# Attention value product reworked to a transposed, 32-wide padded head layout, with an extra PSUM evacuation and transpose, and the fp16 high-part copy moved from GpSimd to ScalarE

A Trainium2 kernel in raw Bass, reviewed for correctness before it was run.

## The reference

~~~python
import numpy as np
import jax
import jax.numpy as jnp
def _softmax(x, axis=-1):
    return jax.nn.softmax(x, axis=axis)
def _gelu(x):
    return jax.nn.gelu(x, approximate=True)
def _silu(x):
    return jax.nn.silu(x)
def _sigmoid(x):
    return jax.nn.sigmoid(x)
def _layernorm(x, axis=-1, eps=1e-05):
    m = jnp.mean(x, axis=axis, keepdims=True)
    v = jnp.var(x, axis=axis, keepdims=True)
    return (x - m) / jnp.sqrt(v + eps)
def _scatter_add(tgt, idx, src, axis=0):
    return tgt.at[idx].add(src)
def _segment_sum(src, seg, n):
    return jax.ops.segment_sum(src, seg, n)
kernel_name = 'mk_seq_preln_d1_jaxref_r8_60642f'
def setup_inputs(seed: int=0):
    np.random.seed(seed)
    _w = jnp.asarray
    def _L0_attn_setup():
        import jax, jax.numpy as jnp
        import numpy as np
        COSINE_SIM_SCALE = 8.0
        LN_EPS = 1e-05
        HEADS = 8
        def _l2norm(t, eps=1e-12):
            return t * jax.lax.rsqrt(jnp.sum(t * t, axis=-1, keepdims=True) + eps)
        key = jax.random.key(seed)
        k1, k2, k3 = jax.random.split(key, 3)
        b, n, dim = (2, 256, 128)
        inner = 64
        return {'x': jax.random.normal(k1, (b, n, dim), dtype=jnp.float32), 'ln_w': jnp.ones((dim,), dtype=jnp.float32), 'ln_b': jnp.zeros((dim,), dtype=jnp.float32), 'w_qkv': jax.random.normal(k2, (dim, 3 * inner), dtype=jnp.float32) * 0.02, 'w_out': jax.random.normal(k3, (inner, dim), dtype=jnp.float32) * 0.02}
    _L0_attn_in = _L0_attn_setup()
    def _L0_ffn_setup():
        import jax, jax.numpy as jnp
        import numpy as np
        D, H, O, E, TOPK = (128, 512, 128, 8, 2)
        B, S = (4, 128)
        key = jax.random.key(seed)
        ks = jax.random.split(key, 12)
        std = 0.02
        return {'hidden_states': jax.random.normal(ks[0], (B, S, D), dtype=jnp.float32), 'norm_weight': jnp.ones((D,), dtype=jnp.float32), 'router_w': jax.random.normal(ks[1], (E, D), dtype=jnp.float32) * std, 'sw1': jax.random.normal(ks[2], (D, H), dtype=jnp.float32) * (1.0 / np.sqrt(D)), 'sb1': jnp.zeros((H,), dtype=jnp.float32), 'sw2': jax.random.normal(ks[3], (H, O), dtype=jnp.float32) * (1.0 / np.sqrt(H)), 'sb2': jnp.zeros((O,), dtype=jnp.float32), 'ew1': jax.random.normal(ks[4], (E, D, H), dtype=jnp.float32) * (1.0 / np.sqrt(D)), 'eb1': jnp.zeros((E, H), dtype=jnp.float32), 'ew2': jax.random.normal(ks[5], (E, H, O), dtype=jnp.float32) * (1.0 / np.sqrt(H)), 'eb2': jnp.zeros((E, O), dtype=jnp.float32)}
    _L0_ffn_in = _L0_ffn_setup()
    _d = {'L0_attn_x': _L0_attn_in['x'], 'L0_attn_ln_w': _L0_attn_in['ln_w'], 'L0_attn_ln_b': _L0_attn_in['ln_b'], 'L0_attn_w_qkv': _L0_attn_in['w_qkv'], 'L0_attn_w_out': _L0_attn_in['w_out'], 'L0_ffn_norm_weight': _L0_ffn_in['norm_weight'], 'L0_ffn_router_w': _L0_ffn_in['router_w'], 'L0_ffn_sw1': _L0_ffn_in['sw1'], 'L0_ffn_sb1': _L0_ffn_in['sb1'], 'L0_ffn_sw2': _L0_ffn_in['sw2'], 'L0_ffn_sb2': _L0_ffn_in['sb2'], 'L0_ffn_ew1': _L0_ffn_in['ew1'], 'L0_ffn_eb1': _L0_ffn_in['eb1'], 'L0_ffn_ew2': _L0_ffn_in['ew2'], 'L0_ffn_eb2': _L0_ffn_in['eb2']}
    _x0 = _d['L0_attn_x']
    _d['L0_attn_x'] = jax.random.normal(jax.random.fold_in(jax.random.key(seed), 1), (32, 256, 128), dtype=_x0.dtype)
    del _x0
    return _d
def reference(L0_attn_x, L0_attn_ln_w, L0_attn_ln_b, L0_attn_w_qkv, L0_attn_w_out, L0_ffn_norm_weight, L0_ffn_router_w, L0_ffn_sw1, L0_ffn_sb1, L0_ffn_sw2, L0_ffn_sb2, L0_ffn_ew1, L0_ffn_eb1, L0_ffn_ew2, L0_ffn_eb2):
    def _L0_attn_ref(x, ln_w, ln_b, w_qkv, w_out):
        import jax, jax.numpy as jnp
        import numpy as np
        COSINE_SIM_SCALE = 8.0
        LN_EPS = 1e-05
        HEADS = 8
        def _l2norm(t, eps=1e-12):
            return t * jax.lax.rsqrt(jnp.sum(t * t, axis=-1, keepdims=True) + eps)
        b, n, dim = x.shape
        h = HEADS
        mu = jnp.mean(x, axis=-1, keepdims=True)
        var = jnp.mean(jnp.square(x - mu), axis=-1, keepdims=True)
        xn = (x - mu) * jax.lax.rsqrt(var + LN_EPS) * ln_w + ln_b
        qkv = xn @ w_qkv
        q, k, v = jnp.split(qkv, 3, axis=-1)
        def to_heads(t):
            return t.reshape(b, n, h, -1).transpose(0, 2, 1, 3)
        q, k, v = map(to_heads, (q, k, v))
        q = _l2norm(q)
        k = _l2norm(k)
        sim = jnp.einsum('bhid,bhjd->bhij', q, k) * COSINE_SIM_SCALE
        causal_mask = jnp.tril(jnp.ones((n, n), dtype=bool))
        sim = jnp.where(causal_mask, sim, jnp.finfo(sim.dtype).min)
        attn = jax.nn.softmax(sim, axis=-1)
        o = jnp.einsum('bhij,bhjd->bhid', attn, v)
        o = o.transpose(0, 2, 1, 3).reshape(b, n, -1)
        return o @ w_out
    def _L0_ffn_ref(hidden_states, norm_weight, router_w, sw1, sb1, sw2, sb2, ew1, eb1, ew2, eb2):
        import jax, jax.numpy as jnp
        import numpy as np
        D, H, O, E, TOPK = (128, 512, 128, 8, 2)
        B, S = (4, 128)
        b, s, d = hidden_states.shape
        var = jnp.mean(jnp.square(hidden_states), axis=-1, keepdims=True)
        normed = hidden_states * jax.lax.rsqrt(var + 1e-08) * norm_weight
        shared = jnp.maximum(normed @ sw1 + sb1, 0.0) @ sw2 + sb2
        flat = normed.reshape(-1, d)
        T = flat.shape[0]
        probs = jax.nn.sigmoid(flat @ router_w.T)
        scores, idx = jax.lax.top_k(probs, TOPK)
        w = scores / (jnp.sum(scores, axis=-1, keepdims=True) + 1e-06)
        comb = jnp.zeros((T, E), dtype=flat.dtype)
        comb = comb.at[jnp.arange(T)[:, None], idx].add(w)
        h = jnp.maximum(jnp.einsum('td,edh->teh', flat, ew1) + eb1[None, :, :], 0.0)
        eo = jnp.einsum('teh,eho->teo', h, ew2) + eb2[None, :, :]
        routed = jnp.einsum('teo,te->to', eo, comb)
        return shared + routed.reshape(b, s, -1)
    x = L0_attn_x
    x = x + _L0_attn_ref(_layernorm(x, axis=-1), L0_attn_ln_w, L0_attn_ln_b, L0_attn_w_qkv, L0_attn_w_out)
    x = x + _L0_ffn_ref(_layernorm(x, axis=-1), L0_ffn_norm_weight, L0_ffn_router_w, L0_ffn_sw1, L0_ffn_sb1, L0_ffn_sw2, L0_ffn_sb2, L0_ffn_ew1, L0_ffn_eb1, L0_ffn_ew2, L0_ffn_eb2)
    return x
_drawn_inputs = setup_inputs
def setup_inputs(seed=0):
    import zlib
    import numpy as np
    out = dict(_drawn_inputs(seed))
    spreads = {'L0_attn_ln_w': (1.0, 0.2),
     'L0_attn_ln_b': (0.0, 0.277),
     'L0_ffn_norm_weight': (1.0, 0.2),
     'L0_ffn_sb1': (0.0, 0.1),
     'L0_ffn_sb2': (0.0, 0.1),
     'L0_ffn_eb1': (0.0, 0.1),
     'L0_ffn_eb2': (0.0, 0.1)}
    factors = {}
    for name, (base, spread) in spreads.items():
        noise = np.random.default_rng([zlib.crc32(name.encode()), seed]).standard_normal(out[name].shape)
        drawn = base * np.exp(spread * noise) if base else spread * noise
        out[name] = jnp.asarray(drawn.astype(out[name].dtype))
    for name, factor in factors.items():
        out[name] = (out[name] * factor).astype(out[name].dtype)
    return out
~~~

## The kernel before

This version passed the check below.

Parts that the change does not touch are left out, as marked.

~~~python
from contextlib import ExitStack
import concourse.bass as bass
from concourse import mybir
def preln_attention_moe(nc, x_in, ln_w, ln_b, w_qkv, w_out, norm_w, router_w,
                        sw1, sb1, sw2, sb2, ew1, eb1, ew2, eb2, out):
    fp32, fp16, u32, i32 = mybir.dt.float32, mybir.dt.float16, mybir.dt.uint32, mybir.dt.int32
    ALU, ACT, AX = mybir.AluOpType, mybir.ActivationFunctionType, mybir.AxisListType
    P = 128
    NSEQ, SEQ, D = x_in.shape
    TPS = SEQ // P
    NT = NSEQ * TPS
    INNER = w_out.shape[0]
    HEADS = 8
    DH = INNER // HEADS
    E, _, HC, H1 = ew1.shape
    H = HC * P
    TOPK = 2
    SIM = 8.0
    LN_EPS, RMS_EPS, L2_EPS, W_EPS = 1e-5, 1e-8, 1e-12, 1e-6
    QKS = 256.0
    PAIRS = HEADS // 2
    VW = DH + 1
    BT = 4
    BLK = BT * P
    NB = NT // BT
    TOKENS = NT * P
    REGION = TOKENS + BLK
    SPARE_ROW = E * REGION
    SLOTS = TOPK * TOKENS // BLK + E
    ctx = ExitStack()
    with ctx:
        def sb(name, shape, dt=fp32):
            return ctx.enter_context(nc.sbuf_tensor(name, shape, dt))
        def pb(name, shape, dt=fp32):
            return ctx.enter_context(nc.psum_tensor(name, shape, dt))
        def sem(name):
            return ctx.enter_context(nc.semaphore(name))
# ... lines 38 to 59 left out
        xc = sb("xc", [P, TPS, D])
        xnT = sb("xnT", [P, TPS, P])
        qksq = sb("qksq", [P, TPS, 2 * INNER])
        ss, ln_ss, qk_r = (sb(n, [P, TPS * 2 * HEADS]) for n in ("ss", "ln_ss", "qk_r"))
        qkn = sb("qkn", [P, 2, TPS * HEADS, DH])
        qk16 = sb("qk16", [P, 2, TPS * HEADS, 4, DH], fp16)
        qkT = sb("qkT", [P, 2, TPS, 2, P], fp16)
        vx = [sb(f"vx{u}", [P, TPS, HEADS, VW]) for u in range(2)]
        probs = [sb(f"probs{k}", [P, 2, 3 * P]) for k in range(PAIRS)]
        rsum = sb("rsum", [P, TPS * HEADS])
        o_sb = sb("o_sb", [P, TPS * HEADS, DH])
        oT = sb("oT", [INNER, TPS, P])
        bn_f, mv_f = sb("bn_f", [P, TPS, 6]), sb("mv_f", [P, TPS, 2])
        ln_f, rstd_f = sb("ln_f", [P, TPS]), sb("rstd_f", [P, TPS])
        z = [sb(f"z{u}", [P, TPS, D]) for u in range(2)]
        nT = [sb(f"nT{u}", [P, TPS, P]) for u in range(2)]
        el = [sb(f"el{u}", [P, TPS, E]) for u in range(2)]
        den, pr = sb("den", [P, TPS, E]), sb("pr", [P, TPS, E])
        top, topi = sb("top", [P, TPS, 8]), sb("topi", [P, TPS, 8], u32)
# ... lines 79 to 102 left out
        sent_rows = nc.dram_tensor("sent_rows", (SPARE_ROW + BLK, D), fp32).ap()
        out_rows = nc.dram_tensor("out_rows", (SLOTS, BLK, D), fp32).ap()
# ... lines 105 to 107 left out
        block = ctx.enter_context(nc.Block())
        def sems(names):
            return (sem(n) for n in names.split())
        x_loaded = [sem("x_loaded0"), sem("x_loaded1")]
        w_small, consts, const_step = sems("w_small consts const_step")
        bn_a_done, mv_a_done, ln_a_done, rstd_a_done, xc_done = sems("bn_a_done mv_a_done ln_a_done rstd_a_done xc_done")
        xT_psum, xnT_done, qkv_psum, sq_done, v_done = sems("xT_psum xnT_done qkv_psum sq_done v_done")
        ss_done, ln_ss_done, qkr_done, qkn_done, hi_done, lo_done = sems("ss_done ln_ss_done qkr_done qkn_done hi_done lo_done")
        qkT_psum, qkT_done, scores_psum, exp_done, mask_done, pv_psum = sems("qkT_psum qkT_done scores_psum exp_done mask_done pv_psum")
        rsum_done, o_done, oT_psum, oT_done, proj_psum, x2_done = sems("rsum_done o_done oT_psum oT_done proj_psum x2_done")
        bn_f_done, mv_f_done, ln_f_done, rstd_f_done, z_done = sems("bn_f_done mv_f_done ln_f_done rstd_f_done z_done")
        zT_psum, nT_done, logits_psum, el_done = sems("zT_psum nT_done logits_psum el_done")
        nT_kept = [sem("nT_kept0"), sem("nT_kept1")]
        route_step, pick_step, picks_done, rank_psum, rank_step, rows_done = sems("route_step pick_step picks_done rank_psum rank_step rows_done")
        rows_sent = [sem("rows_sent0"), sem("rows_sent1")]
        total_done, total_psum, table_step, table_done, filled = sems("total_done total_psum table_step table_done filled")
        xs_in, w1_got, w2_got, b2_got, y_out, got_in = ([sem(f"{n}{u}") for u in range(2)] for n in ("xs_in", "w1_got", "w2_got", "b2_got", "y_out", "got_in"))
        xsT_psum, xsT_done, up_psum, h_done, down_psum, y_done = sems("xsT_psum xsT_done up_psum h_done down_psum y_done")
        rows_staged, acc_step, acc_done, out_sent = sems("rows_staged acc_step acc_done out_sent")
        ROUTE_STEPS, RANK_STEPS = 6, 3
        def wait(eng, semaphore, value):
            if isinstance(value, int) and value <= 0:
                return
            eng.wait_ge(semaphore, value)
        def wait_apart(eng, semaphore, value):
            wait(eng, semaphore, value)
            if not isinstance(value, int):
                eng.nop(nofuse=True)
        LOAD, NORM, FRONT, SOFTMAX, BACK, ROUTE, SEND = range(7)
        STEPS = SEND + 1
        ROUNDS = NSEQ + STEPS - 1
        def rounds(eng, body):
            def one(seq, i):
                body(seq, [(i - k) % 2 for k in range(STEPS)])
            def peeled(i):
# ... lines 143 to 162 left out
        CONSTS = 2
        SMALL = 16 * 9
        UNITS = SLOTS + NB
        @block.sync
        def _(sp):
            small = [(lnw_sb[:, :], ln_w.unsqueeze(1)), (lnb_sb[:, :], ln_b.unsqueeze(1)), (nw_sb[:, :], norm_w.unsqueeze(1)),
                     (wqkv_sb[:, :], w_qkv), (wout_sb[:, :], w_out), (rwT_sb[:, :], router_w),
                     (sw1_sb[:, :, :], sw1[0]), (sw2_sb[:, :, :], sw2[0]), (sb2_sb[:, :], sb2.partition_broadcast(P))]
            def body(seq, par):
                s = seq[LOAD]
                if s is not None:
                    wait(sp, x_loaded[par[LOAD]], in_turn(s, par[LOAD]) - 16)
                    sp.dma_start(seq_tiles(x_all, s), x_in[bass.ds(s, 1), :, :].rearrange("s (t p) d -> p (s t) d", p=P)).then_inc(x_loaded[par[LOAD]], 16)
                if isinstance(s, int) and s == 0:
                    for dst, src in small:
                        sp.dma_start(dst, src).then_inc(w_small, 16)
                s = seq[BACK]
                if s is not None:
# ... lines 181 to 184 left out
            for e in range(E):
                row = sp.value_load(fill_row[0:1, e:e + 1], min_val=e * REGION, max_val=e * REGION + TOKENS)
                sp.dma_start(sent_rows[bass.ds(row, BLK), :].rearrange("(t p) d -> p t d", p=P), zeros[:, :, :]).then_inc(filled, 16)
            sp.dma_start(sent_rows[SPARE_ROW:SPARE_ROW + BLK, :].rearrange("(t p) d -> p t d", p=P), zeros[:, :, :]).then_inc(filled, 16)
            def load_w1(j, u, e):
                sp.dma_start(w1_in[u][:, :, :], ew1[bass.ds(e, 1), :, :, :].rearrange("e p c h -> p (e c) h")).then_inc(w1_got[u], 16)
# ... lines 191 to 223 left out
        def _(pe):
            f_bank, k_bank, o_bank, b_bank = bank[4], bank[5], bank[6], bank[7]
            def x_transposes(s):
                pe.wait_ge(xc_done, s + 1)
                wait(pe, qkn_done, s)
                wait(pe, v_done, s)
                wait(pe, rank_step, (s - 4) * RANK_STEPS + 1)
                for t in range(TPS):
                    mm = nc.tensor.transpose(f_bank[:, t * P:(t + 1) * P], xc[:, t, :], ident[:, :])
                mm.then_inc(xT_psum, 1)
            def qkv(s):
                pe.wait_ge(xnT_done, s + 1)
                for t in range(TPS):
                    mm = nc.tensor.matmul(f_bank[:, t * 3 * INNER:(t + 1) * 3 * INNER], xnT[:, t, :], wqkv_sb[:, :], start=True, stop=True)
                mm.then_inc(qkv_psum, 1)
            def qk_transposes(s):
                pe.wait_ge(hi_done, s + 1)
                pe.wait_ge(lo_done, s + 1)
                wait(pe, qkT_done, s)
                dst = k_bank[:, :].bitcast(fp16)
                for qk in range(2):
                    for t in range(TPS):
                        for g in range(2):
                            n = (qk * TPS + t) * 2 + g
                            src = qk16[:, qk, t * HEADS + 4 * g:t * HEADS + 4 * g + 4, :, :].rearrange("p h c d -> p (h c d)")
                            mm = nc.tensor.transpose(dst[:, n * P:(n + 1) * P], src, ident16[:, :])
                mm.then_inc(qkT_psum, 1)
            def scores(s, k):
                if k == 0:
                    pe.wait_ge(qkT_done, s + 1)
                wait(pe, exp_done, s * PAIRS + k - 1)
                for hh in range(2):
                    g, r = (2 * k + hh) // 4, (2 * k + hh) % 4
                    rows = slice(32 * r, 32 * r + 32)
                    dst = s_bank[k % 2][hh]
                    nc.tensor.matmul(dst[:, 0:3 * P].rearrange("p (b n) -> p b n", b=3)[:, 0:3:2, :], qkT[rows, 1, 0, g, :], qkT[rows, 0, :, g, :], start=True, stop=True)
                    mm = nc.tensor.matmul(dst[:, P:2 * P], qkT[rows, 1, 1, g, :], qkT[rows, 0, 1, g, :], start=True, stop=True)
                mm.then_inc(scores_psum, 1)
            def pv(s, u, k):
                if k == 0:
                    wait(pe, o_done, s)
                    pe.wait_ge(v_done, s + 1)
                pe.wait_ge(mask_done, s * PAIRS + k + 1)
                for hh in range(2):
                    h = 2 * k + hh
                    dst = [o_bank[:, (t * HEADS + h) * VW:(t * HEADS + h + 1) * VW] for t in range(TPS)]
                    p = probs[k]
                    nc.tensor.matmul(dst[0], p[:, hh, 0:P], vx[u][:, 0, h, :], start=True, stop=True)
                    nc.tensor.matmul(dst[1], p[:, hh, 2 * P:3 * P], vx[u][:, 0, h, :], start=True, stop=False)
                    mm = nc.tensor.matmul(dst[1], p[:, hh, P:2 * P], vx[u][:, 1, h, :], start=False, stop=True)
                mm.then_inc(pv_psum, 1)
            def o_transposes(s):
                pe.wait_ge(o_done, s + 1)
                wait_apart(pe, el_done, s)
                for t in range(TPS):
                    mm = nc.tensor.transpose(b_bank[0:INNER, t * P:(t + 1) * P], o_sb[:, t * HEADS:(t + 1) * HEADS, :].rearrange("p h d -> p (h d)"), ident[:, :])
                mm.then_inc(oT_psum, 1)
            def project(s):
                pe.wait_ge(oT_done, s + 1)
                for t in range(TPS):
                    mm = nc.tensor.matmul(b_bank[:, t * D:(t + 1) * D], oT[:, t, :], wout_sb[:, :], start=True, stop=True)
                mm.then_inc(proj_psum, 1)
            def z_transposes(s, u):
                pe.wait_ge(z_done, s + 1)
                for t in range(TPS):
                    mm = nc.tensor.transpose(b_bank[:, t * P:(t + 1) * P], z[u][:, t, :], ident[:, :])
                mm.then_inc(zT_psum, 1)
            def route(s, u):
                pe.wait_ge(nT_done, s + 1)
                for t in range(TPS):
                    mm = nc.tensor.matmul(b_bank[:, t * E:(t + 1) * E], nT[u][:, t, :], rwT_sb[:, :], start=True, stop=True)
                mm.then_inc(logits_psum, 1)
            def ranks(s, u, front):
                pe.wait_ge(picks_done, s + 1)
                if front is not None:
                    pe.wait_ge(qkn_done, front + 1)
                dst = f_bank[:, 0:TPS * E]
                nc.tensor.matmul(dst, before[:, :], picks[u][:, :, :].rearrange("p t e -> p (t e)"), start=True, stop=False)
                nc.tensor.matmul(dst, ones16[:, :], picked[u][:, :, :].rearrange("p t e -> p (t e)"), start=False, stop=True).then_inc(rank_psum, 1)
            def body(seq, par):
                f, a, b, r = seq[FRONT], seq[SOFTMAX], seq[BACK], seq[ROUTE]
                if a is not None:
                    scores(a, 0)
                if f is not None:
                    x_transposes(f)
                if a is not None:
                    scores(a, 1)
                if b is not None:
                    o_transposes(b)
                if a is not None:
                    pv(a, par[SOFTMAX], 0)
                    scores(a, 2)
                if f is not None:
# ... lines 317 to 336 left out
            pe.wait_ge(total_done, 1)
            nc.tensor.matmul(bank[4][:, 0:E], ones16[:, :], total16[:, :], start=True, stop=True).then_inc(total_psum, 1)
            def row_transposes(j, u):
                pe.wait_ge(xs_in[u], in_turn(j, u))
                wait(pe, xsT_done, j - 1)
                for t in range(BT):
                    mm = nc.tensor.transpose(bank[6 + u][:, t * P:(t + 1) * P], xs[u][:, t, :], ident[:, :])
                mm.then_inc(xsT_psum, 1)
            def up(j, w1, rows):
                for c in range(HC):
                    wait(pe, h_done, (j - 1) * HC + c + 1)
                    nc.tensor.matmul(bank[c][:, :], w1[:, c, 1:H1], rows, start=True, stop=True).then_inc(up_psum, 1)
            def down(j, u, w2):
                pe.wait_ge(h_done, (j + 1) * HC)
                wait(pe, y_done, j - 1)
                for t in range(BT):
                    for c in range(HC):
                        mm = nc.tensor.matmul(bank[4 + u][:, t * D:(t + 1) * D], hT[u][:, c, t * P:(t + 1) * P], w2[:, c, :],
                                              start=(c == 0), stop=(c == HC - 1))
                mm.then_inc(down_psum, 1)
            def expert_down(j, u):
                pe.wait_ge(w2_got[u], in_turn(j, u))
                down(j, u, w2_in[u])
            def slot(j, u, first=False, last=False):
                pe.wait_ge(xsT_done, j + 1)
                pe.wait_ge(w1_got[u], in_turn(j, u))
# ... lines 363 to 365 left out
                if not first:
                    expert_down(j - 1, 1 - u)
            def shared(b, u, first=False):
                j = b + SLOTS
                up(j, sw1_sb, nT_all[:, bass.ds(b * BT, BT), :])
# ... lines 371 to 392 left out
        def _(act):
            f_bank, o_bank, b_bank = bank[4], bank[6], bank[7]
            def softmax_exp(s, k):
                act.wait_ge(scores_psum, s * PAIRS + k + 1)
                wait(act, pv_psum, s * PAIRS + k - 3)
                for hh in range(2):
                    ins = nc.scalar.activation(probs[k][:, hh, :], s_bank[k % 2][hh][:, 0:3 * P], ACT.Exp, scale=SIM / QKS ** 2)
                ins.then_inc(exp_done, 1)
            def inverse_root(s, dst, tmp, src, eps, scale, step_done, done):
                nc.scalar.activation(tmp, src, ACT.Ln, bias=eps[:, :], scale=scale).then_inc(step_done, 1)
                act.wait_ge(step_done, s + 1)
                nc.scalar.activation(dst, tmp, ACT.Exp, scale=-0.5).then_inc(done, 1)
            def body(seq, par):
                n, f, a, b = seq[NORM], seq[FRONT], seq[SOFTMAX], seq[BACK]
                if a is not None:
                    softmax_exp(a, 0)
                if f is not None:
                    act.wait_ge(xT_psum, f + 1)
                    nc.scalar.activation(xnT[:, :, :].rearrange("p t n -> p (t n)"), f_bank[:, 0:TPS * P], ACT.Identity,
                                         bias=lnb_sb[:, :], scale=lnw_sb[:, :]).then_inc(xnT_done, 1)
                if a is not None:
                    softmax_exp(a, 1)
                if b is not None:
                    act.wait_ge(oT_psum, b + 1)
                    nc.scalar.copy(oT[:, :, :].rearrange("p t n -> p (t n)"), b_bank[0:INNER, 0:TPS * P]).then_inc(oT_done, 1)
                if f is not None:
                    act.wait_ge(qkv_psum, f + 1)
                    qkv = f_bank[:, 0:TPS * 3 * INNER].rearrange("p (t n) -> p t n", t=TPS)
                    nc.scalar.activation(qksq[:, :, :], qkv[:, :, 0:2 * INNER], ACT.Square).then_inc(sq_done, 1)
                    nc.scalar.copy(vx[par[FRONT]][:, :, :, 0:DH], qkv[:, :, 2 * INNER:3 * INNER].rearrange("p t (h d) -> p t h d", d=DH)).then_inc(v_done, 1)
                if a is not None:
                    softmax_exp(a, 2)
                if f is not None:
                    act.wait_ge(ss_done, f + 1)
                    inverse_root(f, qk_r[:, :], ln_ss[:, :], ss[:, :], eps_l2, QKS ** -2, ln_ss_done, qkr_done)
                if a is not None:
                    softmax_exp(a, 3)
                if b is not None:
                    act.wait_ge(mv_f_done, b + 1)
                    inverse_root(b, rstd_f[:, :], ln_f[:, :], mv_f[:, :, 1], eps_f, 1.0 + RMS_EPS, ln_f_done, rstd_f_done)
                if n is not None:
                    act.wait_ge(mv_a_done, n + 1)
                    inverse_root(n, rstd_a[:, :], ln_a[:, :], mv_a[:, :, 1], eps_a, 1.0 + LN_EPS, ln_a_done, rstd_a_done)
                if b is not None:
                    act.wait_ge(zT_psum, b + 1)
                    wait(act, nT_kept[par[BACK]], in_turn(b, par[BACK]) - 16)
                    nc.scalar.activation(nT[par[BACK]][:, :, :].rearrange("p t n -> p (t n)"), b_bank[:, 0:TPS * P], ACT.Copy,
                                         scale=nw_sb[:, :]).then_inc(nT_done, 1)
                    act.wait_ge(logits_psum, b + 1)
                    nc.scalar.activation(el[par[BACK]][:, :, :].rearrange("p t e -> p (t e)"), b_bank[:, 0:TPS * E], ACT.Exp,
                                         scale=-1.0).then_inc(el_done, 1)
            nc.scalar.preload_act_table_set("natural_log_exp_and_others")
            act.wait_ge(w_small, SMALL)
            act.wait_ge(consts, CONSTS)
            rounds(act, body)
            def rows_scaled(j, u):
                act.wait_ge(xsT_psum, j + 1)
                nc.scalar.activation(xsT[u][:, :], bank[6 + u][:, :], ACT.Copy, scale=nw_sb[:, :]).then_inc(xsT_done, 1)
            def hidden(j, u, w1):
                wait(act, down_psum, j - 1)
                for c in range(HC):
                    act.wait_ge(up_psum, j * HC + c + 1)
                    nc.scalar.activation(hT[u][:, c, :], bank[c][:, :], ACT.Relu, bias=w1[:, c, 0:1]).then_inc(h_done, 1)
            def slot(j, u, last=False):
                hidden(j, u, w1_in[u])
                if not last:
# ... lines 459 to 467 left out
            with act.Fori(0, NB - 1, 2) as r:
                for u in range(2):
                    hidden(r + (u + SLOTS), u, sw1_sb)
        @block.gpsimd
        def _(pool):
            nc.gpsimd.memset(ident[:, :], 1.0)
            nc.gpsimd.memset(before[:, :], 1.0)
            nc.gpsimd.memset(ones16[:, :], 1.0)
            nc.gpsimd.memset(zeros[:, :, :], 0.0)
            nc.gpsimd.memset(eps_a[:, :], LN_EPS * LN_EPS)
            nc.gpsimd.memset(eps_f[:, :], LN_EPS * RMS_EPS)
            nc.gpsimd.memset(eps_l2[:, :], L2_EPS * QKS ** -2)
            for u in range(2):
                nc.gpsimd.memset(picks[u][:, :, :], 0.0)
                nc.gpsimd.memset(picked[u][:, :, :], 0.0)
                nc.gpsimd.memset(vx[u][:, :, :, DH:VW], 1.0)
            nc.gpsimd.iota(expert_no[:, :], [[1, E]], base=0, channel_multiplier=0, allow_small_or_imprecise_dtypes=True)
            nc.gpsimd.iota(region_row[:, :], [[REGION, E]], base=0, channel_multiplier=0, allow_small_or_imprecise_dtypes=True)
            nc.gpsimd.iota(slot_no[:, :], [[1, SLOTS]], base=0, channel_multiplier=0, allow_small_or_imprecise_dtypes=True).then_inc(const_step, 1)
            pool.wait_ge(const_step, 1)
            nc.gpsimd.affine_select(out=ident[:, :], in_=ident[:, :], compare_op=ALU.is_equal, fill=0.0, base=0,
                                    pattern=[[-1, P]], channel_multiplier=1).then_inc(consts, 1)
            nc.gpsimd.affine_select(out=before[:, :], in_=before[:, :], compare_op=ALU.is_gt, fill=0.0, base=0,
                                    pattern=[[1, P]], channel_multiplier=-1)
            pool.wait_ge(consts, 1)
            nc.gpsimd.tensor_copy(ident16[:, :], ident[:, :]).then_inc(consts, 1)
            def mask(s, k):
                wait_apart(pool, exp_done, s * PAIRS + k + 1)
                diag = probs[k][:, :, 0:2 * P]
                nc.gpsimd.affine_select(out=diag, in_=diag, compare_op=ALU.is_ge, fill=0.0, base=0,
                                        pattern=[[0, 2], [0, 2], [1, P]], channel_multiplier=-1).then_inc(mask_done, 1)
            def send(s, u, t):
                for k in range(TOPK):
                    nc.gpsimd.indirect_dma_start(out=sent_rows, out_offset=bass.IndirectOffsetOnAxis(ap=row_u[u][:, t, k:k + 1], axis=0),
                                                 in_=z[u][:, t, :], in_offset=None).then_inc(rows_sent[u], 16)
            def body(seq, par):
                f, a, d = seq[FRONT], seq[SOFTMAX], seq[SEND]
                if a is not None:
                    mask(a, 0)
                if d is not None:
                    wait_apart(pool, rows_done, d + 1)
                    send(d, par[SEND], 0)
                if a is not None:
                    mask(a, 1)
                if d is not None:
                    send(d, par[SEND], 1)
                if a is not None:
                    mask(a, 2)
                if f is not None:
                    wait_apart(pool, qkn_done, f + 1)
                    for qk in range(2):
                        dst = qk16[:, 0, :, 0:2, :] if qk == 0 else qk16[:, 1, :, 0:4:2, :]
                        ins = nc.gpsimd.tensor_copy(dst, qkn[:, qk, :, :].unsqueeze(2).broadcast_to((P, TPS * HEADS, 2, DH)))
                    ins.then_inc(hi_done, 1)
                if a is not None:
                    mask(a, 3)
            rounds(pool, body)
            def load_rows(j, u):
                row = pool.value_load(slot_ri[0:1, bass.ds(j, 1)], min_val=0, max_val=SPARE_ROW)
                pool.dma_start(xs[u][:, :, :], sent_rows[bass.ds(row, BLK), :].rearrange("(t p) d -> p t d", p=P)).then_inc(xs_in[u], 16)
            pool.wait_ge(table_done, 1)
            for u in range(2):
                pool.wait_ge(rows_sent[u], 16 * TPS * TOPK * (NSEQ // 2))
            pool.wait_ge(filled, 16 * (E + 1))
            for j in range(2):
                load_rows(j, j)
            with pool.Fori(2, SLOTS - 1, 2) as r:
                for u in range(2):
                    wait_apart(pool, xsT_psum, r + (u - 1))
                    load_rows(r + u, u)
            def gather(b, u):
                wait_apart(pool, acc_done, b - 1)
                wait_apart(pool, rows_staged, b + 1)
                for t in range(BT):
                    for k in range(TOPK):
                        nc.gpsimd.indirect_dma_start(out=got[u][:, t, k, :], out_offset=None, in_=out_rows.rearrange("j n d -> (j n) d"),
                                                     in_offset=bass.IndirectOffsetOnAxis(ap=rows_st[u][:, t, k:k + 1], axis=0)).then_inc(got_in[u], 16)
            for u in range(2):
                pool.wait_ge(y_out[u], 16 * (SLOTS // 2))
            pairs(pool, gather, NB)
        @block.vector
        def _(dve):
            f_bank, k_bank, o_bank, b_bank = bank[4], bank[5], bank[6], bank[7]
            def moments(s, src, bn, mv, bn_done, mv_done):
                for t in range(TPS):
                    ins = nc.vector.bn_stats(bn[:, t, :], seq_tile(src, s, t).rearrange("p a d -> p (a d)"))
                ins.then_inc(bn_done, 1)
                wait_apart(dve, bn_done, s + 1)
                for t in range(TPS):
                    ins = nc.vector.bn_aggr(mv[:, t, :], bn[:, t, :])
                ins.then_inc(mv_done, 1)
            def centre(s, dst, mv, rstd, done):
                for t in range(TPS):
                    ins = nc.vector.tensor_scalar(dst[:, t, :], seq_tile(x_all, s, t).rearrange("p a d -> p (a d)"), mv[:, t, 0:1], rstd[:, t:t + 1],
                                                  ALU.subtract, ALU.mult)
                ins.then_inc(done, 1)
            def qk_lengths(s):
                dve.wait_ge(sq_done, s + 1)
                nc.vector.reduce_sum(ss[:, :], qksq[:, :, :].rearrange("p t (h d) -> p (t h) d", d=DH), AX.X).then_inc(ss_done, 1)
            def qk_normalise(s):
                dve.wait_ge(v_done, s + 1)
                dve.wait_ge(qkr_done, s + 1)
                qkv = f_bank[:, 0:TPS * 3 * INNER].rearrange("p (t n) -> p t n", t=TPS)
                r = qk_r[:, :].rearrange("p (t q h) -> p t q h", t=TPS, q=2)
                for qk in range(2):
                    ins = nc.vector.tensor_tensor(qkn[:, qk, :, :].rearrange("p (t h) d -> p t h d", t=TPS),
                                                  qkv[:, :, qk * INNER:(qk + 1) * INNER].rearrange("p t (h d) -> p t h d", d=DH),
                                                  r[:, :, qk, :].unsqueeze(3).broadcast_to((P, TPS, HEADS, DH)), ALU.mult)
                ins.then_inc(qkn_done, 1)
            def qk_low(s):
                dve.wait_ge(hi_done, s + 1)
                for qk in range(2):
                    dst = qk16[:, 0, :, 2:4, :] if qk == 0 else qk16[:, 1, :, 1:4:2, :]
                    ins = nc.vector.tensor_tensor(dst, qkn[:, qk, :, :].unsqueeze(2).broadcast_to((P, TPS * HEADS, 2, DH)),
                                                  qk16[:, qk, :, 0:1, :].broadcast_to((P, TPS * HEADS, 2, DH)), ALU.subtract)
                ins.then_inc(lo_done, 1)
            def qk_evacuate(s):
                dve.wait_ge(qkT_psum, s + 1)
                nc.vector.tensor_copy(qkT[:, :, :, :, :].rearrange("p q t g n -> p (q t g n)"), k_bank[:, :].bitcast(fp16)).then_inc(qkT_done, 1)
            def normalise_o(s):
                dve.wait_ge(pv_psum, (s + 1) * PAIRS)
                pvo = o_bank[:, 0:TPS * HEADS * VW].rearrange("p (h d) -> p h d", d=VW)
                nc.vector.reciprocal(rsum[:, :], pvo[:, :, DH]).then_inc(rsum_done, 1)
                dve.wait_ge(rsum_done, s + 1)
                nc.vector.tensor_tensor(o_sb[:, :, :], pvo[:, :, 0:DH], rsum[:, :].unsqueeze(2).broadcast_to((P, TPS * HEADS, DH)),
                                        ALU.mult).then_inc(o_done, 1)
            def residual(s):
                dve.wait_ge(proj_psum, s + 1)
                nc.vector.tensor_tensor(seq_tiles(x_all, s), seq_tiles(x_all, s), b_bank[:, 0:TPS * D].rearrange("p (t d) -> p t d", t=TPS),
                                        ALU.add).then_inc(x2_done, 1)
                wait_apart(dve, x2_done, s + 1)
                moments(s, x_all, bn_f, mv_f, bn_f_done, mv_f_done)
            def choose(s, u):
                def step(n):
                    wait_apart(dve, route_step, s * ROUTE_STEPS + n)
                dve.wait_ge(el_done, s + 1)
                nc.vector.tensor_scalar(den[:, :, :], el[u][:, :, :], 1.0, None, ALU.add).then_inc(route_step, 1)
                step(1)
                nc.vector.reciprocal(pr[:, :, :], den[:, :, :]).then_inc(route_step, 1)
                step(2)
                for t in range(TPS):
                    ins = nc.vector.max(top[:, t, :], pr[:, t, :])
                ins.then_inc(route_step, 1)
                step(3)
                for t in range(TPS):
# ... lines 613 to 627 left out
            def number(s, u):
                dve.wait_ge(rank_psum, s + 1)
                nc.vector.tensor_tensor(rank[:, :, :], f_bank[:, 0:TPS * E].rearrange("p (t e) -> p t e", t=TPS),
                                        region_row[:, :].unsqueeze(1).broadcast_to((P, TPS, E)), ALU.add).then_inc(rank_step, 1)
                dve.wait_ge(rank_step, s * RANK_STEPS + 1)
                nc.vector.tensor_tensor(rank_k[:, :, :, :], chosen[u][:, :, :, :], rank[:, :, :].unsqueeze(2).broadcast_to((P, TPS, TOPK, E)),
# ... lines 634 to 639 left out
            def body(seq, par):
                n, f, a, b, r = (seq[k] for k in (NORM, FRONT, SOFTMAX, BACK, ROUTE))
                if a is not None:
                    qk_evacuate(a)
                if b is not None:
                    normalise_o(b)
                if r is not None:
                    choose(r, par[ROUTE])
                if f is not None:
                    qk_lengths(f)
                if n is not None:
                    wait_apart(dve, x_loaded[par[NORM]], in_turn(n, par[NORM]))
                    moments(n, x_all, bn_a, mv_a, bn_a_done, mv_a_done)
                if b is not None:
                    residual(b)
                if f is not None:
                    qk_normalise(f)
                if b is not None:
                    dve.wait_ge(rstd_f_done, b + 1)
                    wait(dve, rows_sent[par[BACK]], in_turn(b, par[BACK], 16 * TPS * TOPK) - 16 * TPS * TOPK)
                    centre(b, z[par[BACK]], mv_f, rstd_f, z_done)
                if f is not None:
                    qk_low(f)
                if r is not None:
                    number(r, par[ROUTE])
                if n is not None:
# ... lines 666 to 669 left out
            steps = [0]
            def then_step(ins):
                steps[0] += 1
                ins.then_inc(table_step, 1)
                dve.wait_ge(table_step, steps[0])
            nc.vector.tensor_tensor(total16[:, :], picked[1][:, 1, :], picks[1][:, 1, :], ALU.add).then_inc(total_done, 1)
# ... lines 676 to 694 left out
            def slot_output(j, u):
                dve.wait_ge(b2_got[u], in_turn(j, u))
                wait(dve, y_out[u], in_turn(j, u) - 16)
                dve.wait_ge(down_psum, j + 1)
                nc.vector.tensor_tensor(y[u][:, :, :], bank[4 + u][:, :].rearrange("p (t d) -> p t d", t=BT),
                                        b2_in[u][:, :].unsqueeze(1).broadcast_to((P, BT, D)), ALU.add).then_inc(y_done, 1)
            for j in range(2):
                slot_output(j, j)
# ... lines 703 to 710 left out
            def stage_rows(b, u):
                nc.vector.tensor_copy(rows_st[u][:, :, :].rearrange("p t k -> p (t k)"), rows_out[:, bass.ds(b * (BT * TOPK), BT * TOPK)]).then_inc(rows_staged, 1)
            def combine(b, u, last=False):
                tokens = x_all[:, bass.ds(b * BT, BT), :]
                dve.wait_ge(down_psum, b + (SLOTS + 1))
                nc.vector.tensor_tensor(y[u][:, :, :], bank[4 + u][:, :].rearrange("p (t d) -> p t d", t=BT),
                                        sb2_sb[:, :].unsqueeze(1).broadcast_to((P, BT, D)), ALU.add).then_inc(y_done, 1)
                dve.wait_ge(y_done, b + (SLOTS + 1))
                nc.vector.tensor_tensor(tokens, tokens, y[u][:, :, :], ALU.add).then_inc(acc_step, 1)
# ... lines 720 to 722 left out
                for k in range(TOPK):
                    dve.wait_ge(acc_step, b * TOPK + (k + 1))
                    for t in range(BT):
                        acc = x_all[:, bass.ds(b * BT + t, 1), :].rearrange("p a d -> p (a d)")
                        g = gates[:, bass.ds(b * BT + t, 1), k:k + 1].rearrange("p a e -> p (a e)")
                        ins = nc.vector.scalar_tensor_tensor(acc, got[u][:, t, k, :], g, acc, ALU.mult, ALU.add)
                    ins.then_inc(acc_step if k + 1 < TOPK else acc_done, 1)
            for u in range(2):
                wait(dve, y_out[u], 16 * (SLOTS // 2))
                stage_rows(u, u)
            with dve.Fori(0, NB - 3, 2) as r:
# ... lines 734 to 737 left out
_INS = ["L0_attn_x", "L0_attn_ln_w", "L0_attn_ln_b", "L0_attn_w_qkv", "L0_attn_w_out", "L0_ffn_norm_weight", "L0_ffn_router_w",
        "L0_ffn_sw1", "L0_ffn_sb1", "L0_ffn_sw2", "L0_ffn_sb2", "L0_ffn_ew1", "L0_ffn_eb1", "L0_ffn_ew2", "L0_ffn_eb2"]
def kernel(**inputs):
# ... lines 741 to 756 left out
    for name in _INS:
        a = _np.ascontiguousarray(given[name])
        arrays[f"in_{name}_dram"] = a
        args.append(nc.dram_tensor(f"in_{name}_dram", a.shape, _mybir.dt.from_np(a.dtype), kind="ExternalInput").ap())
    shape = _np.shape(inputs["L0_attn_x"])
    args.append(nc.dram_tensor("out_0_dram", shape, _mybir.dt.float32, kind="ExternalOutput").ap())
# ... lines 763 to 766 left out
~~~

## The change

The value product now keeps V stationary and streams the probabilities, so each head needs two matmuls instead of three. Each head's output is padded to 32 rows and lands in one PSUM quadrant. ScalarE evacuates the transposed result to `oT_raw`, and four full 128×128 transposes bring it back to token-major form for the softmax division. The fp16 high-part copy moves to ScalarE to unload GpSimd, and `qk_normalise` moves ahead of `residual` so that this copy is not held up.

~~~diff
--- before.py
+++ after.py
@@ -18,9 +18,9 @@
     SIM = 8.0
     LN_EPS, RMS_EPS, L2_EPS, W_EPS = 1e-5, 1e-8, 1e-12, 1e-6
     QKS = 256.0
     PAIRS = HEADS // 2
-    VW = DH + 1
+    VW = 32
     BT = 4
     BLK = BT * P
     NB = NT // BT
     TOKENS = NT * P
@@ -65,8 +65,9 @@
         qk16 = sb("qk16", [P, 2, TPS * HEADS, 4, DH], fp16)
         qkT = sb("qkT", [P, 2, TPS, 2, P], fp16)
         vx = [sb(f"vx{u}", [P, TPS, HEADS, VW]) for u in range(2)]
         probs = [sb(f"probs{k}", [P, 2, 3 * P]) for k in range(PAIRS)]
+        oT_raw = sb("oT_raw", [P, BLK])
         rsum = sb("rsum", [P, TPS * HEADS])
         o_sb = sb("o_sb", [P, TPS * HEADS, DH])
         oT = sb("oT", [INNER, TPS, P])
         bn_f, mv_f = sb("bn_f", [P, TPS, 6]), sb("mv_f", [P, TPS, 2])
@@ -113,9 +114,9 @@
         bn_a_done, mv_a_done, ln_a_done, rstd_a_done, xc_done = sems("bn_a_done mv_a_done ln_a_done rstd_a_done xc_done")
         xT_psum, xnT_done, qkv_psum, sq_done, v_done = sems("xT_psum xnT_done qkv_psum sq_done v_done")
         ss_done, ln_ss_done, qkr_done, qkn_done, hi_done, lo_done = sems("ss_done ln_ss_done qkr_done qkn_done hi_done lo_done")
         qkT_psum, qkT_done, scores_psum, exp_done, mask_done, pv_psum = sems("qkT_psum qkT_done scores_psum exp_done mask_done pv_psum")
-        rsum_done, o_done, oT_psum, oT_done, proj_psum, x2_done = sems("rsum_done o_done oT_psum oT_done proj_psum x2_done")
+        oT_out, heads_psum, rsum_done, o_done, oT_psum, oT_done, proj_psum, x2_done = sems("oT_out heads_psum rsum_done o_done oT_psum oT_done proj_psum x2_done")
         bn_f_done, mv_f_done, ln_f_done, rstd_f_done, z_done = sems("bn_f_done mv_f_done ln_f_done rstd_f_done z_done")
         zT_psum, nT_done, logits_psum, el_done = sems("zT_psum nT_done logits_psum el_done")
         nT_kept = [sem("nT_kept0"), sem("nT_kept1")]
         route_step, pick_step, picks_done, rank_psum, rank_step, rows_done = sems("route_step pick_step picks_done rank_psum rank_step rows_done")
@@ -260,22 +261,26 @@
                     mm = nc.tensor.matmul(dst[:, P:2 * P], qkT[rows, 1, 1, g, :], qkT[rows, 0, 1, g, :], start=True, stop=True)
                 mm.then_inc(scores_psum, 1)
             def pv(s, u, k):
                 if k == 0:
-                    wait(pe, o_done, s)
+                    wait(pe, oT_out, s)
                     pe.wait_ge(v_done, s + 1)
                 pe.wait_ge(mask_done, s * PAIRS + k + 1)
                 for hh in range(2):
-                    h = 2 * k + hh
-                    dst = [o_bank[:, (t * HEADS + h) * VW:(t * HEADS + h + 1) * VW] for t in range(TPS)]
-                    p = probs[k]
-                    nc.tensor.matmul(dst[0], p[:, hh, 0:P], vx[u][:, 0, h, :], start=True, stop=True)
-                    nc.tensor.matmul(dst[1], p[:, hh, 2 * P:3 * P], vx[u][:, 0, h, :], start=True, stop=False)
-                    mm = nc.tensor.matmul(dst[1], p[:, hh, P:2 * P], vx[u][:, 1, h, :], start=False, stop=True)
+                    g, q = (2 * k + hh) // 4, (2 * k + hh) % 4
+                    dst = o_bank[32 * q:32 * q + VW, :].rearrange("p (t g n) -> p g t n", t=TPS, g=2)[:, g, :, :]
+                    p = probs[k][:, hh, :].rearrange("p (b n) -> p b n", b=3)
+                    nc.tensor.matmul(dst, vx[u][:, 0, 2 * k + hh, :], p[:, 0:3:2, :], start=True, stop=False)
+                    mm = nc.tensor.matmul(dst[:, 1, :], vx[u][:, 1, 2 * k + hh, :], p[:, 1, :], start=False, stop=True)
                 mm.then_inc(pv_psum, 1)
+            def head_transposes(s):
+                pe.wait_ge(oT_out, s + 1)
+                wait(pe, el_done, s)
+                for n in range(2 * TPS):
+                    mm = nc.tensor.transpose(b_bank[:, n * P:(n + 1) * P], oT_raw[:, n * P:(n + 1) * P], ident[:, :])
+                mm.then_inc(heads_psum, 1)
             def o_transposes(s):
-                pe.wait_ge(o_done, s + 1)
-                wait_apart(pe, el_done, s)
+                wait_apart(pe, o_done, s + 1)
                 for t in range(TPS):
                     mm = nc.tensor.transpose(b_bank[0:INNER, t * P:(t + 1) * P], o_sb[:, t * HEADS:(t + 1) * HEADS, :].rearrange("p h d -> p (h d)"), ident[:, :])
                 mm.then_inc(oT_psum, 1)
             def project(s):
@@ -303,8 +308,10 @@
             def body(seq, par):
                 f, a, b, r = seq[FRONT], seq[SOFTMAX], seq[BACK], seq[ROUTE]
                 if a is not None:
                     scores(a, 0)
+                if b is not None:
+                    head_transposes(b)
                 if f is not None:
                     x_transposes(f)
                 if a is not None:
                     scores(a, 1)
@@ -403,8 +410,11 @@
                 act.wait_ge(step_done, s + 1)
                 nc.scalar.activation(dst, tmp, ACT.Exp, scale=-0.5).then_inc(done, 1)
             def body(seq, par):
                 n, f, a, b = seq[NORM], seq[FRONT], seq[SOFTMAX], seq[BACK]
+                if b is not None:
+                    act.wait_ge(pv_psum, (b + 1) * PAIRS)
+                    nc.scalar.copy(oT_raw[:, :], o_bank[:, :]).then_inc(oT_out, 1)
                 if a is not None:
                     softmax_exp(a, 0)
                 if f is not None:
                     act.wait_ge(xT_psum, f + 1)
@@ -424,8 +434,14 @@
                     softmax_exp(a, 2)
                 if f is not None:
                     act.wait_ge(ss_done, f + 1)
                     inverse_root(f, qk_r[:, :], ln_ss[:, :], ss[:, :], eps_l2, QKS ** -2, ln_ss_done, qkr_done)
+                if f is not None:
+                    act.wait_ge(qkn_done, f + 1)
+                    for qk in range(2):
+                        dst = qk16[:, 0, :, 0:2, :] if qk == 0 else qk16[:, 1, :, 0:4:2, :]
+                        ins = nc.scalar.copy(dst, qkn[:, qk, :, :].unsqueeze(2).broadcast_to((P, TPS * HEADS, 2, DH)))
+                    ins.then_inc(hi_done, 1)
                 if a is not None:
                     softmax_exp(a, 3)
                 if b is not None:
                     act.wait_ge(mv_f_done, b + 1)
@@ -479,9 +495,10 @@
             nc.gpsimd.memset(eps_l2[:, :], L2_EPS * QKS ** -2)
             for u in range(2):
                 nc.gpsimd.memset(picks[u][:, :, :], 0.0)
                 nc.gpsimd.memset(picked[u][:, :, :], 0.0)
-                nc.gpsimd.memset(vx[u][:, :, :, DH:VW], 1.0)
+                nc.gpsimd.memset(vx[u][:, :, :, DH:VW], 0.0)
+                nc.gpsimd.memset(vx[u][:, :, :, DH:DH + 1], 1.0)
             nc.gpsimd.iota(expert_no[:, :], [[1, E]], base=0, channel_multiplier=0, allow_small_or_imprecise_dtypes=True)
             nc.gpsimd.iota(region_row[:, :], [[REGION, E]], base=0, channel_multiplier=0, allow_small_or_imprecise_dtypes=True)
             nc.gpsimd.iota(slot_no[:, :], [[1, SLOTS]], base=0, channel_multiplier=0, allow_small_or_imprecise_dtypes=True).then_inc(const_step, 1)
             pool.wait_ge(const_step, 1)
@@ -500,9 +517,9 @@
                 for k in range(TOPK):
                     nc.gpsimd.indirect_dma_start(out=sent_rows, out_offset=bass.IndirectOffsetOnAxis(ap=row_u[u][:, t, k:k + 1], axis=0),
                                                  in_=z[u][:, t, :], in_offset=None).then_inc(rows_sent[u], 16)
             def body(seq, par):
-                f, a, d = seq[FRONT], seq[SOFTMAX], seq[SEND]
+                a, d = seq[SOFTMAX], seq[SEND]
                 if a is not None:
                     mask(a, 0)
                 if d is not None:
                     wait_apart(pool, rows_done, d + 1)
@@ -512,14 +529,8 @@
                 if d is not None:
                     send(d, par[SEND], 1)
                 if a is not None:
                     mask(a, 2)
-                if f is not None:
-                    wait_apart(pool, qkn_done, f + 1)
-                    for qk in range(2):
-                        dst = qk16[:, 0, :, 0:2, :] if qk == 0 else qk16[:, 1, :, 0:4:2, :]
-                        ins = nc.gpsimd.tensor_copy(dst, qkn[:, qk, :, :].unsqueeze(2).broadcast_to((P, TPS * HEADS, 2, DH)))
-                    ins.then_inc(hi_done, 1)
                 if a is not None:
                     mask(a, 3)
             rounds(pool, body)
             def load_rows(j, u):
@@ -584,10 +595,10 @@
             def qk_evacuate(s):
                 dve.wait_ge(qkT_psum, s + 1)
                 nc.vector.tensor_copy(qkT[:, :, :, :, :].rearrange("p q t g n -> p (q t g n)"), k_bank[:, :].bitcast(fp16)).then_inc(qkT_done, 1)
             def normalise_o(s):
-                dve.wait_ge(pv_psum, (s + 1) * PAIRS)
-                pvo = o_bank[:, 0:TPS * HEADS * VW].rearrange("p (h d) -> p h d", d=VW)
+                dve.wait_ge(heads_psum, s + 1)
+                pvo = b_bank[:, :].rearrange("p (h d) -> p h d", d=VW)
                 nc.vector.reciprocal(rsum[:, :], pvo[:, :, DH]).then_inc(rsum_done, 1)
                 dve.wait_ge(rsum_done, s + 1)
                 nc.vector.tensor_tensor(o_sb[:, :, :], pvo[:, :, 0:DH], rsum[:, :].unsqueeze(2).broadcast_to((P, TPS * HEADS, DH)),
                                         ALU.mult).then_inc(o_done, 1)
@@ -649,12 +660,12 @@
                     qk_lengths(f)
                 if n is not None:
                     wait_apart(dve, x_loaded[par[NORM]], in_turn(n, par[NORM]))
                     moments(n, x_all, bn_a, mv_a, bn_a_done, mv_a_done)
+                if f is not None:
+                    qk_normalise(f)
                 if b is not None:
                     residual(b)
-                if f is not None:
-                    qk_normalise(f)
                 if b is not None:
                     dve.wait_ge(rstd_f_done, b + 1)
                     wait(dve, rows_sent[par[BACK]], in_turn(b, par[BACK], 16 * TPS * TOPK) - 16 * TPS * TOPK)
                     centre(b, z[par[BACK]], mv_f, rstd_f, z_done)
~~~

## The check

The check is the build for the chip, then a run in the instruction-level simulator with its race detector on. The run must end, and the outputs must be finite and agree with the reference within bounds. The ways it can end:

A. it passes
B. a data race: two accesses to the same memory (SBUF, PSUM or DRAM) that nothing orders, a PSUM bank conflict among them
C. a semaphore race: a wait that different increments can meet, or an increment or clear that is not ordered with a wait and can change what the wait sees
D. deadlock or hang: instructions wait on each other for ever, whether the build finds the cycle, the simulator stops, or the run times out
E. NaN or inf turns up in an output or on the way
F. wrong values: finite, but they differ from the reference by more than the check allows
G. a read of memory that was never written or still holds another tile's data, or an access out of bounds
H. the build refuses the kernel: no space, an operand or instruction that the hardware rules do not allow, or a check of the builder such as low-precision accumulation
I. the chip stops the program with an error

## The review, before the run

**Layout.** Scores leave k0·q0 in block 0, k1·q1 in block 1 and k0·q1 in block 2. The first matmul streams `p[:, 0:3:2, :]` against V block 0 into t=0 and t=1. The second adds block 1 against V block 1 into `dst[:, 1, :]`. Both are right.

Column t·256+g·128+n on partition 32q+d becomes, after transpose n=2t+g, column (2t+g)·128+32q+d. With `d=VW` the head index is 8t+4g+q, which matches `o_sb` and `rsum`. There are 16 groups of 32 columns, exactly the 512-column bank.

**Written bits.** `start=True` clears bits over the bank on the written quadrant only. Heads 4g+q with g=0 and g=1 share a quadrant, but g=0 has finished accumulating at k=0 or 1, before g=1 starts at k=2 or 3. The PSUM page of the Trainium skill says the data survive the clear. The t=0 half never sees `stop=True`, which has no hardware effect.

**Uninitialised reads.** Four quadrants, two g and two t cover all of `o_bank` before the ACT copy. `vx` columns 0:8 come from ACT, column 8 is one and columns 9:32 are zero.

**o_bank.** ACT reads after `act.wait_ge(pv_psum, (b + 1) * PAIRS)`. PE rewrites after `wait(pe, oT_out, s)`. DVE no longer touches the bank. In the expert phase PE reuses bank 6 having already waited for the last `oT_out`.

**b_bank.** `head_transposes` waits for `el_done` ≥ s, which closes every access of the previous sequence. DVE reads after `heads_psum`. `o_transposes` overwrites only after `o_done`. No two engines overlap on the bank.

**oT_raw.** Its next ACT write follows ACT's own wait on `oT_psum`. PE signals that after the head transposes, so the reuse is ordered.

**o_sb and rsum.** Their next write follows a `heads_psum` that PE raises after the earlier `o_transposes`.

**qk16 and qkn.** ACT writes after `qkn_done`. DVE raises that after `qk_evacuate(f-1)` has waited for the earlier transposes. `qk_low` waits for `hi_done` before `qkn` is rewritten. `hi_done` still gets one increment per sequence.

**Deadlock.** ACT now waits for `qkn_done` before `softmax_exp(a, 3)`. DVE's `qk_normalise(f)` itself waits only for `v_done` and `qkr_done`, both earlier in ACT order. `residual`, which needs PE's projection, now comes afterwards.

PE runs scores(a,0), head transposes, scores(a,1), then `o_transposes`. DVE's `normalise_o` needs only `heads_psum` and the evacuation before it. `rstd_f` and `qk_low` keep their old order relative to `exp(a,3)`. No cycle appears.

**Space and counts.** `vx` grows by about 2.9 KB in total and `oT_raw` adds 2 KB per partition. The two added semaphores leave the total near 80 of the 256 on the core, of which some are reserved. The names and targets of the `sems` unpacking match, eight each.

**Hardware rules.** Output partitions start at 0/32/64/96 with 32 columns and a moving size of 256, all legal per the tensor engine page. The old scores matmuls already used base partition 96 on the row side. Broadcast reads and strided fp16 writes in SBUF suit ACT.

**Numerics.** The products and the sum column are the same as before. The low part subtracts whatever high part ACT actually wrote, so the split stays consistent.

**Least trusted.** `nc.gpsimd.memset(vx[u][:, :, :, DH:VW], 0.0)` is followed by `nc.gpsimd.memset(vx[u][:, :, :, DH:DH + 1], 1.0)` on overlapping bytes with no wait between. This is a write after a write on one engine. Each GpSimd core owns its own 16 partitions in both instructions, so the order per byte holds; the GpSimd page's hazard is a read of another core's partitions. Readers wait on `consts`, raised by a later Pool instruction. A detector that demands a semaphore for any same-engine overlap would object here. The half-closed accumulation group is the second doubt.

Chances: A 0.69, B 0.14, C 0.01, D 0.03, E 0.01, F 0.03, G 0.02, H 0.06, I 0.01.

Forecast: A

## The result

The version failed with a data race.

~~~text
RaceCondition: Single-core race (core 0)
WRITE(vx0) without proper synchronization with prior op WRITE(vx0) which is Pool instruction #14, but this WRITE is only synchronized with Pool instructions through #4.
Prior Instruction I-2160 :  PL Memset out=[dt.float32@vx0_set+8:[[512, 128], [32, 16], [1, 24]]] mode=Const constant=0 
Current Instruction I-2161 :  PL Memset out=[dt.float32@vx0_set+8:[[512, 128], [32, 16]]] mode=Const constant=1065353216 
~~~

## The repair

A later version passed the same check. Against the failing version:

~~~diff
--- before.py
+++ after.py
@@ -490,19 +490,19 @@
             nc.gpsimd.memset(before[:, :], 1.0)
             nc.gpsimd.memset(ones16[:, :], 1.0)
             nc.gpsimd.memset(zeros[:, :, :], 0.0)
             nc.gpsimd.memset(eps_a[:, :], LN_EPS * LN_EPS)
             nc.gpsimd.memset(eps_f[:, :], LN_EPS * RMS_EPS)
             nc.gpsimd.memset(eps_l2[:, :], L2_EPS * QKS ** -2)
             for u in range(2):
                 nc.gpsimd.memset(picks[u][:, :, :], 0.0)
                 nc.gpsimd.memset(picked[u][:, :, :], 0.0)
-                nc.gpsimd.memset(vx[u][:, :, :, DH:VW], 0.0)
+                nc.gpsimd.memset(vx[u][:, :, :, DH + 1:VW], 0.0)
                 nc.gpsimd.memset(vx[u][:, :, :, DH:DH + 1], 1.0)
             nc.gpsimd.iota(expert_no[:, :], [[1, E]], base=0, channel_multiplier=0, allow_small_or_imprecise_dtypes=True)
             nc.gpsimd.iota(region_row[:, :], [[REGION, E]], base=0, channel_multiplier=0, allow_small_or_imprecise_dtypes=True)
             nc.gpsimd.iota(slot_no[:, :], [[1, SLOTS]], base=0, channel_multiplier=0, allow_small_or_imprecise_dtypes=True).then_inc(const_step, 1)
             pool.wait_ge(const_step, 1)
             nc.gpsimd.affine_select(out=ident[:, :], in_=ident[:, :], compare_op=ALU.is_equal, fill=0.0, base=0,
                                     pattern=[[-1, P]], channel_multiplier=1).then_inc(consts, 1)
             nc.gpsimd.affine_select(out=before[:, :], in_=before[:, :], compare_op=ALU.is_gt, fill=0.0, base=0,
                                     pattern=[[1, P]], channel_multiplier=-1)
~~~

## Why

The change sets `VW = 32` where it was `DH + 1`. DH is 64 / 8 = 8, so the constant part of each head in `vx` grows from one column, 8, to 24 columns, 8 to 31. The old single fill with 1.0 becomes two fills:

`nc.gpsimd.memset(vx[u][:, :, :, DH:VW], 0.0)`
`nc.gpsimd.memset(vx[u][:, :, :, DH:DH + 1], 1.0)`

The first writes columns 8 to 31 and the second writes column 8 again. Nothing stands between them: no increment on the first and no wait before the second.

The message matches these two lines. Both writes start at `vx0_set+8`. The row step 512 is TPS·HEADS·VW = 2·8·32, and `[32, 16]` walks the 16 head slots of a partition. The prior write has a further `[1, 24]`, which is columns 8 to 31. The current write has no such dimension, so it touches one column per slot. Its constant 1065353216 is 0x3F800000, the fp32 bit pattern of 1.0. The two writes therefore share 16 words on each of the 128 partitions. The name `vx0` places the report at u = 0.

The instruction count fits as well. Seven memsets stand before the loop. At u = 0, `picks` and `picked` are the eighth and ninth and the zero fill of `vx` is the tenth. If four Pool instructions precede the block, the tenth is #14, and "only synchronized with Pool instructions through #4" means that nothing inside this block has yet been waited for. What those four are is not shown.

The first Pool wait in the block is `pool.wait_ge(const_step, 1)`. The increment it waits for sits on the `slot_no` iota, after both fills. It orders later work behind the fills and cannot order one fill behind the other. The detector gave no credit for issue order between these two Pool writes. It wanted a completed wait between them, and this is the one pair that the run reported. The u = 1 trip has the same pair on `vx1`; the run never reported it.

The repair is one line, `nc.gpsimd.memset(vx[u][:, :, :, DH + 1:VW], 0.0)`. The zero fill now covers columns 9 to 31 and the one fill covers column 8. Every word of columns 8 to 31 is written once by the fills, so no order between them is needed. This is a cure, because the conflict is gone and not hidden: the final contents are the intended ones in either order. A semaphore between the two fills should also satisfy the detector, but that was not run.

Nothing else differs in the repaired version, and it passed. The transposed value product, the extra evacuation through `oT_raw`, the four head transposes, the high-part copy on ScalarE and the moved `qk_normalise` are thereby cleared for this check.

The evidence does not show what values the failing version would have produced with the detector off.

## On a chip

Harm on a chip is not shown, and the page on GPSIMD in the Trainium skill points towards none: each Q7 core works on its own 16 partitions in every instruction, so both writes to a word come from one core, and the hazard it describes is a read of partitions that another core wrote. No page states that one core's writes from consecutive instructions land in order. If they did swap, column 8 would hold 0.0, the sum column would be zero and `reciprocal` would divide by it; this was not run.

## The review in hindsight

The review found the right two lines, named them as least trusted, and even wrote "A detector that demands a semaphore for any same-engine overlap would object here." It then chose A and gave B 0.14.

The step that went wrong is "Each GpSimd core owns its own 16 partitions in both instructions, so the order per byte holds". That answers what the silicon may do, whereas the check is a race detector whose rule was left open. "Readers wait on `consts`" settles readers, which were not in question.

The code gave evidence about the rule before any run. On the same engine, `pool.wait_ge(const_step, 1)` stands before the `affine_select` that rewrites `ident` in place, and `pool.wait_ge(consts, 1)` stands before `ident16` is copied from it. VectorE does likewise with `dve.wait_ge(rsum_done, s + 1)` between its own write and read. In these places the version that passed puts completed waits between overlapping same-engine accesses, and the two new fills departed from that habit. The accumulating matmuls on TensorE overlap with no wait and passed, so the habit was evidence for Pool and VectorE and not a rule for every engine.

Nothing in the runs speaks against the other findings: the repaired version keeps that code and passes, including the half-closed accumulation group listed as the second doubt.

## What to carry to other kernels

When a padded layout replaces a single constant fill with a clear followed by a narrower fill, work out the column ranges of both writes. If they overlap and no completed wait lies between them, this race detector can report a race even when both are on one engine and adjacent in program order, as it did here for two Pool memsets. Making the ranges disjoint removes the need for a semaphore between two such fills; their readers must still be ordered behind them. A wait that comes after both writes orders later work behind them, not one write behind the other.
